# A change to a kernel

A Trainium2 kernel in raw Bass. Each change is traced through the code before it is run; then its result is given, and at the end why.

## The inputs

The reference program's inputs, by name, type and shape:

~~~text
x: float32 [32, 256, 128]
adj: float32 [32, 256, 256]
L0_gnn_epsilon: float32 []
L0_gnn_W1: float32 [128, 512]
L0_gnn_b1: float32 [512]
L0_gnn_rms_weight: float32 [512]
L0_gnn_W2: float32 [512, 128]
L0_gnn_b2: float32 [128]
L0_ffn_W_gat: float32 [128, 16]
L0_ffn_att_src: float32 [4, 4]
L0_ffn_att_dst: float32 [4, 4]
L0_ffn_b_gat: float32 [16]
L0_ffn_ln_gamma: float32 [16]
L0_ffn_ln_beta: float32 [16]
L0_ffn_W1: float32 [4, 128, 256]
L0_ffn_b1: float32 [4, 256]
L0_ffn_W2: float32 [4, 256, 128]
L0_ffn_b2: float32 [4, 128]
L0_ffn_edge_index: int32 [2, 524288]
~~~

## The kernel

This version passes the check below. Parts that the changes do not touch are left out, as marked.

~~~python
from contextlib import ExitStack
import concourse.bass as bass
from concourse import mybir
P = 128
GRAPHS, NODES, D = 32, 256, 128
H = 512
M = GRAPHS * NODES
TILES = M // P
EXPERTS, HEADS, F = 4, 4, 256
HK = HEADS * EXPERTS
EDGES = 524288
ECOLS = EDGES // P
ETILES = ECOLS + TILES
QUARTER = ECOLS // 4
# ... lines 15 to 31 stand in the diff
HC = H // P
FC = EXPERTS * F // P
GROUP, PAIR = 2 * P, 2
ARENA = 8 * OWNED * 2 + OWNED * ROW + 12 * OWNED
GROUPS = M // GROUP
KEPT = GROUPS // 4
EO = EXPERTS * D
BLOCK, SLOTS = 3, 4
BLOCKS = (GROUPS - KEPT) // BLOCK
VECTOR_BLOCKS = BLOCKS - 1
def build(nc, x, adj, eps, W1, b1, rms_w, W2, b2, W_gat, att_src, att_dst, b_gat, ln_g, ln_b,
          We1, be1, We2, be2, edges, out):
    fp32, i32, bf16 = mybir.dt.float32, mybir.dt.int32, mybir.dt.bfloat16
    ALU, ACT, AX = mybir.AluOpType, mybir.ActivationFunctionType, mybir.AxisListType
    ctx = ExitStack()
    with ctx:
        def sb(name, shape, dt=fp32):
            return ctx.enter_context(nc.sbuf_tensor("sb_" + name, shape, dt))
        def pb(name, shape, dt=fp32):
            return ctx.enter_context(nc.psum_tensor("ps_" + name, shape, dt))
        def sem(name):
            return ctx.enter_context(nc.semaphore(name))
        table = nc.dram_tensor("table", [M + 1, ROW], fp32, kind="Internal").ap()
        state = nc.dram_tensor("state", [M + 1, ROW], fp32, kind="Internal").ap()
        ident = sb("ident", [P, P])
        ones = sb("ones", [P, P])
# ... lines 58 to 71 left out
        we1 = sb("we1", [P, EXPERTS, F])
        be1_c = sb("be1_c", [P, FC])
        we2 = sb("we2", [P, FC, D])
        be2_r = sb("be2_r", [P, EO])
# ... lines 76 to 82 stand in the diff
                n = 1
                for k in shape:
                    n *= k
                words = n if dt in (fp32, i32) else (n + 1) // 2
                t = arena[:, take.at:take.at + words]
                take.at += words
                assert take.at <= ARENA, take.at
                t = t if dt == fp32 else t.bitcast(dt)
                letters = "abcd"[:len(shape)]
                if len(shape) > 1:
                    t = t.rearrange(f"p ({' '.join(letters)}) -> p {' '.join(letters)}",
                                    **{c: k for c, k in zip(letters[1:], shape[1:])})
                return t
            take.at = at
            return take
# ... lines 98 to 112 stand in the diff
        take = region(shared)
        xn = take([2, 2, D])
        adjT = take([2, 2, NODES])
        aggT = take([2, NODES])
# ... lines 117 to 119 left out
        assert take.at <= keys_at
        take = region(keys_at + ECOLS)
# ... lines 122 to 125 left out
        take = region(0)
        terms = take([8, OWNED])
        ow = take([2, HEADS, OWNED])
        own = take([OWNED])
        rows = take([OWNED, ROW])
        assert take.at == keys_at + ECOLS
        idxT = take([OWNED], i32)
        dloT = take([OWNED], bf16)
        take.at += OWNED // 2
        parts_at = take.at
        bi = take([OWNED], i32)
        bw = take([8, OWNED])
        def parts_in(at):
            return region(at)([CHUNKS, BATCH, 3, ROW], bf16)
        part_words = CHUNKS * BATCH * 3 * ROW // 2
# ... lines 141 to 147 stand in the diff
        srcs = take([ETILES], i32)
        dsts = take([ETILES], i32)
        take = region(0)
        hh = [take([FC, GROUP]) for _ in range(2)]
        eo = take([2, PAIR, EO])
        assert take.at <= 2 * 8 * OWNED
        eo_back = region(ARENA - SLOTS * BLOCK * PAIR * EO)([SLOTS, BLOCK * PAIR, EO])
        eo_kept = x2nT[:, :].rearrange("p (t c) -> p t c", c=EO)
        iota_lo = sb("iota_lo", [P, P, FB], bf16)
# ... lines 157 to 173 stand in the diff
        mv = sb("mv", [P, 2, 2, 2])
        var = sb("var", [P, 6])
        root = sb("root", [P, 6])
# ... lines 177 to 180 left out
        idx = sb("idx", [P, 2], i32)
# ... lines 182 to 191 left out
        sidx = sb("sidx", [P, 1], i32)
        late = sb("late", [P, 2 * TILES * (ROW + HK)])
        agg = late[:, 0:TILES * ROW].rearrange("p (t c) -> p t c", c=ROW)
        odd = late[0:OWN, TILES * ROW:2 * TILES * ROW].rearrange("p (t c) -> p t c", c=ROW)
        gf = late[:, 2 * TILES * ROW:TILES * (2 * ROW + HK)].rearrange("p (t c) -> p t c", c=HK)
        gw = late[:, TILES * (2 * ROW + HK):].rearrange("p (t c) -> p t c", c=HK)
# ... lines 198 to 203 stand in the diff
                  for k in range(2)]
        hot = [late[:, 2 * TILES * ROW:2 * TILES * ROW + CHUNKS * OWN * BATCH // 2].bitcast(bf16)
               .rearrange("p (c n b) -> p c n b", c=CHUNKS, b=BATCH), hot_over_terms]
        iota_batch = w1[:, 0:OWN * BATCH // 2].bitcast(bf16).rearrange("p (n b) -> p n b", b=BATCH)
# ... lines 208 to 219 left out
        bank_S = ps_four[:, 3, :]
# ... lines 221 to 224 left out
        ps_B = bank_O[:, 2 * D:2 * D + 2 * ROW]
        ps_F = bank_O[:, 0:TILES]
        ps_R, ps_X = bank_S[:, 0:NODES], bank_S[:, NODES:2 * NODES]
# ... lines 228 to 240 stand in the diff
                 "eq_ready", "as_in_psum", "mnew_ready", "ee_ready", "vals_ready", "sum_in_psum", "newrow_ready",
                 "setup_chain", "edge_chain", "gate_chain", "comb_chain", "ln1_stats", "ln1_mv", "ln2_stats",
                 "ln2_mv", "ms_ready", "newton", "root_ready", "rb_in_psum", "rb_ready", "gate_newton", "agg_in",
                 "gates_e", "gates_exp", "gates_ready", "hh_in_psum", "hh_ready", "eo_in_psum", "eo_used",
                 "combined", "others_combined", "sum_chain", "gated", "iota_done", "zero_done"]
# ... lines 246 to 253 stand in the diff
        out_stored = [sem(f"out_stored{p}") for p in range(2)]
        eo_stored = [sem(f"eo_stored{p}") for p in range(2)]
        quarter_loaded = [sem(f"quarter_loaded{k}") for k in range(4)]
        eo_loaded = [sem(f"eo_loaded{k}") for k in range(SLOTS)]
# ... lines 258 to 262 left out
        tab_t = table[0:M, :].rearrange("(g u q) c -> g q u c", u=2, q=P)
        FIRST, LOOP_FROM, LOOP_TO, END = -2, 6, GRAPHS - 2, GRAPHS + 5
        def piped(eng, step):
            for i in range(FIRST, LOOP_FROM):
                step(i, i % 2)
            with eng.Fori(LOOP_FROM // 2, LOOP_TO // 2) as j:
# ... lines 269 to 272 left out
        def on(i, lag):
            return not isinstance(i, int) or 0 <= i - lag < GRAPHS
        def some(eng, semaphore, value, most=GRAPHS):
            if not isinstance(value, int):
# ... lines 277 to 279 left out
        def alone(eng):
            eng.wait_ge(s["pool_const"], 2)
        def half(i, p):
            return (i - p) // 2 if isinstance(i, int) else (i - p) >> 1
        def batch_rows(k):
            return rows.rearrange("p (c n) v -> p c n v", c=CHUNKS)[:, :, k * BATCH:(k + 1) * BATCH, :]
# ... lines 286 to 290 left out
        def _(sp):
# ... lines 292 to 311 left out
                (lnb_r[:, :], ln_b[None, :].to_broadcast([P, HK])),
            ):
                with nc.allow_non_contiguous_dma(reason="small constants"):
# ... lines 315 to 323 stand in the diff
                    some(sp, x_loaded[p], 16 * half(i + 2, p), None)
                    sp.dma_start(xs[:, bass.ds(2 * (i + 2), 2), :], x_t[bass.ds(i + 2, 1), :, :, :][0]).then_inc(x_loaded[p], 16)
                if on(i, -1):
                    some(sp, s["adjT_in_psum"], i)
                    sp.dma_start(adjs[:, q, :, :], adj_t[bass.ds(i + 1, 1), :, :, :][0]).then_inc(adj_loaded[q], 16)
                if on(i, 5):
# ... lines 330 to 338 stand in the diff
                sp.dma_start(a_dst[:, :, :], table[0:M, HEADS:2 * HEADS].rearrange("(t q) c -> q t c", q=P)).then_inc(s["last_loaded"], 16)
            sp.dma_start(last_node[:, :], table[M - 1:M, :].to_broadcast([P, ROW])).then_inc(s["last_loaded"], 16)
            def ostore(g, p):
                sp.wait_ge(s["eo_used"], PAIR * g + PAIR)
                sp.dma_start(out_g[bass.ds(g, 1), :, :][0], eo[:, p, :, :].rearrange("p k c -> p (k c)")).then_inc(eo_stored[p], 16)
            with sp.Fori(0, (GROUPS - KEPT) // 2) as j:
# ... lines 345 to 347 left out
            sp.dma_start(agg[OWN:P, :, :], odd[:, :, :]).then_inc(s["odd_moved"], 16)
            sp.wait_ge(s["redo_ready"], 1)
            again = sp.value_load(redo[0:1, 0:1], min_val=0, max_val=1)
            with sp.If(again > 0):
                sp.wait_ge(s["sorted_over"], 1)
                sp.dma_start(srcs[:, 0:ECOLS], edges[0, :].rearrange("(p c) -> p c", p=P)).then_inc(s["edges_loaded"], 16)
                sp.dma_start(dsts[:, 0:ECOLS], edges[1, :].rearrange("(p c) -> p c", p=P)).then_inc(s["edges_loaded"], 16)
                sp.dma_start(table[M:M + 1, :], zrow[0:1, :]).then_inc(s["state_init"], 16)
                sp.dma_start(state[M:M + 1, :], st0[0:1, :]).then_inc(s["state_init"], 16)
# ... lines 357 to 360 left out
                sp.dma_start(agg[:, :, :], state[0:M, :].rearrange("(t q) c -> q t c", q=P)).then_inc(s["agg_in"], 16)
            def rstore(g, n, signal):
                sp.dma_start(out_t[bass.ds(g, n), :, :, :].rearrange("g q u d -> q g u d"),
                             xs[:, bass.ds(PAIR * g, PAIR * n), :].rearrange("q (g u) d -> q g u d", g=n)).then_inc(signal, 16)
# ... lines 365 to 378 left out
            for p in range(2):
                sp.wait_ge(eo_stored[p], 16 * (GROUPS - KEPT) // 2)
                sp.wait_ge(tb_stored[p], 16 * GRAPHS // 2)
        @block.gpsimd
        def _(pool):
            pool.memset(ident[:, :], 0.0).then_inc(s["const_a"], 1)
            pool.memset(ones[:, :], 1.0).then_inc(s["const_a"], 1)
            pool.wait_ge(s["const_a"], 2)
            pool.affine_select(out=ident[:, :], in_=ident[:, :], compare_op=ALU.not_equal, fill=1.0,
                               base=0, pattern=[[-1, P]], channel_multiplier=1).then_inc(s["pool_const"], 1)
            pool.affine_select(out=lower[:, :], in_=ones[:, :], compare_op=ALU.is_gt, fill=0.0,
                               base=0, pattern=[[-1, P]], channel_multiplier=1).then_inc(s["pool_const"], 1)
# ... lines 391 to 450 stand in the diff
                pool.wait_ge(s["sorted_over"], 1)
                pool.iota(srcs[:, ECOLS:ETILES], pattern=[[P, TILES]], base=0, channel_multiplier=1).then_inc(s["iota_done"], 1)
                pool.iota(dsts[:, ECOLS:ETILES], pattern=[[P, TILES]], base=0, channel_multiplier=1).then_inc(s["iota_done"], 1)
                pool.wait_ge(s["state_init"], 16 * (TILES + 2))
                last_row = pool.to_reg(M)
                def gather(rows, source, column, signal):
                    pool.indirect_dma_start(rows[:, :], None, source, bass.IndirectOffsetOnAxis(ap=idx[:, column:column + 1], axis=0),
                                            bounds_check=last_row, oob_is_err=False).then_inc(signal, 16)
                def edge_tile(t, p):
                    done, indices = pool.to_reg(t + 1), pool.to_reg(2 * t + 2)
                    alone(pool)
                    pool.wait_ge(s["idx_ready"], indices)
                    gather(srow, table, 0, src_in[p])
                    gather(drow, table, 1, dst_in[p])
                    gather(strow, state, 1, state_in[p])
                    alone(pool)
                    pool.wait_ge(s["newrow_ready"], done)
                    pool.indirect_dma_start(state, bass.IndirectOffsetOnAxis(ap=sidx[:, 0:1], axis=0), newrow[:, :], None,
                                            bounds_check=last_row, oob_is_err=False).then_inc(row_stored[p], 16)
                with pool.Fori(0, ETILES // 2) as j:
# ... lines 471 to 482 left out
        def _(pe):
            pe.wait_ge(s["pool_const"], 2)
            pe.wait_ge(s["weights"], 16 * 16)
            def step(i, p):
                q = 1 - p
                if on(i, 0):
                    pe.wait_ge(adj_loaded[p], 16 * half(i, p) + 16)
                    some(pe, s["adjT_ready"], i)
                    for nt in range(2):
                        for mt in range(2):
                            last = nc.tensor.transpose(ps_T[:, mt, nt * P:(nt + 1) * P],
                                                       adjs[:, p, nt, mt * P:(mt + 1) * P], ident[:, :])
                    last.then_inc(s["adjT_in_psum"], 1)
# ... lines 496 to 504 left out
                if on(i, 1):
                    pe.wait_ge(s["aggT_ready"], i)
# ... lines 507 to 509 left out
                    last.then_inc(s["h_in_psum"], 1)
                if on(i, 0):
                    pe.wait_ge(s["xn_ready"], i + 1)
                    pe.wait_ge(s["adjT_ready"], i + 1)
                    some(pe, s["aggT_ready"], i)
# ... lines 515 to 518 left out
                    last.then_inc(s["aggT_in_psum"], 1)
                if on(i, 3):
# ... lines 521 to 523 left out
                    for nt in range(2):
                        nc.tensor.matmul(ps_O[:, nt, :], ones[0:1, :], b2_r[:, :], start=True, stop=False)
# ... lines 526 to 529 left out
                if on(i, 2):
# ... lines 531 to 533 left out
                    for u in range(2):
                        last = nc.tensor.matmul(ps_R[:, u * P:(u + 1) * P], root[:, 2 + u:3 + u].to_broadcast([P, P]),
                                                ident[:, :], start=True, stop=True)
                    last.then_inc(s["rb_in_psum"], 1)
                if on(i, 4):
                    pe.wait_ge(s["x2n_ready"], i - 3)
                    some(pe, s["x2nT_ready"], i - 4)
                    for u in range(2):
                        last = nc.tensor.transpose(ps_X[:, u * P:(u + 1) * P], x2n[:, p, u, :], ident[:, :])
                    last.then_inc(s["x2nT_in_psum"], 1)
                if on(i, 1):
                    pe.wait_ge(s["sq_ready"], i)
                    some(pe, s["ms_ready"], i + 3, None)
                    some(pe, s["aggT_ready"], i + 1)
                    for u in range(2):
                        for c in range(HC):
# ... lines 550 to 555 stand in the diff
                for k in range(2):
                    last = nc.tensor.transpose(halfH[c][:, k * P:(k + 1) * P], bw[:, k, c * P:(c + 1) * P], ident[:, :])
                last.then_inc(s["idx_in_psum"], 1)
            obank = [bank_T[:, :], bank_A[:, :]]
            pe.wait_ge(s["idx_done"], CHUNKS)
            def experts(g, p, outs):
                def counts(b):
                    pe.wait_ge(s["hot_built"], 4 * g + b + 1)
                    for c in range(FB):
                        last = nc.tensor.matmul(ps_F, hot_lo[b % 2][:, :, c], hot_hi[b % 2][:, :, c],
                                                start=(isinstance(g, int) and g + b + c == 0),
                                                stop=(isinstance(g, int) and g == GROUPS - 1 and b == 3 and c == FB - 1))
                    last.then_inc(s["hot_used"], 1)
                more = not isinstance(g, int) or g < GROUPS
                for k in range(PAIR):
                    if more:
                        for e in (2 * k, 2 * k + 1):
                            some(pe, s["hh_ready"], 4 * g + e - 3, None)
                            for c in range(2):
                                last = nc.tensor.matmul(halfH[e][:, c * GROUP:(c + 1) * GROUP], we1[:, e, c * P:(c + 1) * P],
                                                        x2nT[:, bass.ds(g * GROUP, GROUP)], start=True, stop=True)
# ... lines 577 to 591 left out
            with pe.Fori(2, GROUPS // 2 - 1) as j:
# ... lines 593 to 595 left out
            experts(GROUPS - 1, 1, True)
            experts(GROUPS, 0, True)
            pe.wait_ge(s["eo_used"], TILES)
            pe.wait_ge(s["far_added"], 1)
# ... lines 600 to 606 stand in the diff
                    last = nc.tensor.transpose(banks[n % 8][:, c * P:(c + 1) * P], rows[:, c * P:(c + 1) * P, n], ident[:, :])
                last.then_inc(s["terms_in_psum"], 1)
            for k in range(2 * HEADS):
                pe.wait_ge(s["back_ready"], 1)
# ... lines 611 to 613 left out
                for c in range(CHUNKS):
                    last = nc.tensor.transpose(banks[k][:, c * P:(c + 1) * P], wt[:, c * P:(c + 1) * P], ident[:, :])
                last.then_inc(s["back_in_psum"], 1)
            for k in range(P // BATCH):
# ... lines 618 to 621 left out
                for b in range(BATCH):
                    at = b % 4 * 3 * ROW
                    for c in range(CHUNKS):
                        last = nc.tensor.matmul(sums[k % 2][0:OWN, b // 4, at:at + 3 * ROW], hot[k % 2][:, c, :, b],
# ... lines 626 to 629 left out
            with pe.If(again > 0):
                def edge_tile(t, p, j):
                    pe.wait_ge(s["dstf_ready"], t + 1)
                    pe.wait_ge(src_in[p], 16 * j + 16)
                    nc.tensor.matmul(bank_T[:, 0:P], dstf[:, 0:1].to_broadcast([P, P]), ident[:, :], start=True, stop=True)
                    for h in range(HEADS):
                        last = nc.tensor.matmul(halfH[0][:, h * P:(h + 1) * P], srow[:, h:h + 1].to_broadcast([P, P]),
                                                ident[:, :], start=True, stop=True)
                    last.then_inc(s["as_in_psum"], 1)
                    pe.wait_ge(s["vals_ready"], t + 1)
                    nc.tensor.matmul(bank_S[:, 0:ACC], eq[:, :], vals[:, :], start=True, stop=True).then_inc(s["sum_in_psum"], 1)
                with pe.Fori(0, ETILES // 2) as j:
# ... lines 642 to 644 left out
        def _(act):
            for c in range(4):
                act.wait_ge(s["valid_ready"], c + 1)
# ... lines 648 to 653 stand in the diff
                q = 1 - p
                if on(i, 1):
                    act.wait_ge(s["h_in_psum"], i)
                    some(act, s["ss_in_psum"], i - 2)
                    for c in range(HC):
                        last = nc.scalar.activation(sq[:, q, c, :], ps_H[:, q, c, :], ACT.Square, bias=b1_c[:, c:c + 1])
                    last.then_inc(s["sq_ready"], 1)
                if on(i, 0):
                    act.wait_ge(s["aggT_in_psum"], i + 1)
                    some(act, s["h_in_psum"], i - 1)
                    nc.scalar.activation(aggT[:, p, :], ps_A, ACT.Identity).then_inc(s["aggT_ready"], 1)
                if on(i, 2):
# ... lines 666 to 668 left out
                    nc.scalar.activation(rb[:, :], ps_R, ACT.Identity).then_inc(s["rb_ready"], 1)
                if on(i, 4):
                    act.wait_ge(s["x2nT_in_psum"], i - 3)
                    some(act, s["tb_in_psum"], i - 5)
                    nc.scalar.activation(x2nTc[:, p, :], ps_X, ACT.Identity)
                    nc.scalar.activation(x2nT[:, bass.ds((i - 4) * NODES, NODES)], ps_X,
                                         ACT.Identity).then_inc(s["x2nT_ready"], 1)
                if on(i, 2):
                    act.wait_ge(s["u_ready"], i - 1)
                    some(act, s["o_in_psum"], i - 3)
                    for c in range(HC):
                        last = nc.scalar.activation(ss[:, p, c, :], uu[:, p, c, :], ACT.Silu, scale=rms_c[:, c:c + 1])
                    last.then_inc(s["s_ready"], 1)
            piped(act, step)
            def experts(g, p):
                some(act, s["eo_in_psum"], 2 * g - 2, None)
                for e in range(EXPERTS):
                    act.wait_ge(s["hh_in_psum"], 4 * g + e + 1)
                    for c in range(2):
                        last = nc.scalar.activation(hh[p][:, 2 * e + c, :], halfH[e][:, c * GROUP:(c + 1) * GROUP], ACT.Gelu,
                                                    bias=be1_c[:, 2 * e + c:2 * e + c + 1])
# ... lines 690 to 692 left out
            with act.Fori(1, GROUPS // 2) as j:
                experts(2 * j, 0)
                experts(2 * j + 1, 1)
            for n in range(8):
                act.wait_ge(s["terms_in_psum"], n + 1)
                nc.scalar.activation(terms[:, n, :], banks[n][:, 0:OWNED], ACT.Identity).then_inc(s["terms_ready"], 1)
            act.wait_ge(s["exp_in"], 1)
            nc.scalar.activation(terms[:, 0:HEADS, :], terms[:, 0:HEADS, :], ACT.Exp).then_inc(s["exp_done"], 1)
            for k in range(HEADS, 2 * HEADS):
                act.wait_ge(s["back_in_psum"], k + 1)
                nc.scalar.activation(rows[:, :, k], banks[k][:, 0:OWNED], ACT.Identity).then_inc(s["weights_back"], 1)
            for k in range(HEADS):
                nc.scalar.activation(rows[:, :, k], banks[k][:, 0:OWNED], ACT.Identity).then_inc(s["maxima_back"], 1)
            act.wait_ge(s["maxima_back"], HEADS)
            act.wait_ge(s["vals_made"], 1)
            def hi(k):
                if k >= 3:
                    act.wait_ge(s["agg_in_psum"], k - 2)
                nc.scalar.activation(parts[k % 3][:, :, :, 0, :], batch_rows(k), ACT.Identity).then_inc(s["hi_ready"], 1)
            hi(0)
            hi(1)
            for k in range(P // BATCH):
                act.wait_ge(s["rem_ready"], k + 1)
                nc.scalar.activation(parts[k % 3][:, :, :, 1, :], batch_rows(k), ACT.Identity).then_inc(s["mid_ready"], 1)
                if k + 2 < P // BATCH:
                    hi(k + 2)
            act.wait_ge(s["merge_in"], 1)
            nc.scalar.activation(agg[:, :, 0:HEADS], agg[:, :, 0:HEADS], ACT.Exp)
            nc.scalar.activation(far_e[:, :, :], far_e[:, :, :], ACT.Exp).then_inc(s["merge_exp"], 1)
            act.wait_ge(s["redo_ready"], 1)
# ... lines 723 to 741 left out
        def _(dve):
            V = nc.vector
            prep_n = [0]
            def plink(ins):
                prep_n[0] += 1
                ins.then_inc(s["prep"], 1)
                dve.wait_ge(s["prep"], prep_n[0])
            w = [work[:, k, :] for k in range(3)]
            for c in range(4):
                dve.wait_ge(quarter_loaded[c], 32)
                at = slice(c * QUARTER, (c + 1) * QUARTER)
                kc = keys.rearrange("p g n -> p (g n)")[:, at].bitcast(i32)
                sc_, dc, vc = src[:, at], dst[:, at], valid[:, c, :]
                V.tensor_scalar(vc, dc, float(M), None, ALU.is_lt).then_inc(s["valid_ready"], 1)
                dve.wait_ge(s["valid_ready"], c + 1)
                plink(V.scalar_tensor_tensor(w[1], sc_, float(M - 1), vc, ALU.is_lt, ALU.mult))
                V.tensor_tensor(w[0], sc_, w[1], ALU.mult)
                plink(V.tensor_tensor(w[2], vc, w[1], ALU.subtract))
                plink(V.scalar_tensor_tensor(w[2], dc, float(K_FAR), w[2], ALU.add, ALU.mult))
                V.scalar_tensor_tensor(dc, dc, float(K_REAL), w[1], ALU.add, ALU.mult)
                plink(V.tensor_tensor(w[2].bitcast(i32), w[2], w[0], ALU.add))
                plink(V.scalar_tensor_tensor(kc, dc, 13, w[2].bitcast(i32), ALU.logical_shift_left, ALU.bitwise_or))
            sorts = [0]
            def top(sources, outs, passes):
                for n in range(passes):
                    marks = []
                    for x_, o in zip(sources, outs):
                        V.max(o[:, 8 * n:8 * n + 8], x_).then_inc(s["sorted_"], 1)
                        sorts[0] += 1
                        marks.append(sorts[0])
                    for x_, o, mark in zip(sources, outs, marks):
                        dve.wait_ge(s["sorted_"], mark)
                        V.match_replace(x_, o[:, 8 * n:8 * n + 8], x_, 0.0).then_inc(s["sorted_"], 1)
                        sorts[0] += 1
                    dve.wait_ge(s["sorted_"], sorts[0])
            def take_keys(first, past):
                for g in range(0, ECOLS // SEG, 4):
                    top([keys[:, g + u, :] for u in range(4)], [lev1[:, g + u, first:past] for u in range(4)], (past - first) // 8)
            take_keys(0, REAL1)
            first_real = 2.0 ** -125
            assert K_REAL << 13 == 1 << 24
            plink(V.scalar_tensor_tensor(real1, lev1[:, :, 0:REAL1], first_real, lev1[:, :, 0:REAL1], ALU.is_ge, ALU.mult))
# ... lines 784 to 806 stand in the diff
                ins.then_inc(s["setup_chain"], 1)
                dve.wait_ge(s["setup_chain"], setup[0])
            dve.wait_ge(s["weights"], 16 * 16)
            dve.wait_ge(s["pool_const"], 2)
            link1(V.memset(epsI[:, :], 0.0))
            for k in (0, 3):
                link1(V.tensor_scalar(epsI[:, k * P:(k + 1) * P], ident[:, :], eps_c[:, 0:1], None, ALU.mult))
# ... lines 814 to 821 left out
            def mean_var(k, n, src, stats, mvs):
# ... lines 823 to 825 left out
                alone(dve)
# ... lines 827 to 830 left out
            def rsqrt(name, v, y, w, scratch, count, fillers=()):
# ... lines 832 to 838 left out
                chain(V.tensor_scalar(y.bitcast(i32), v.bitcast(i32), 1, None, ALU.logical_shift_right))
                V.tensor_scalar(w, v, -0.5, None, ALU.mult)
                chain(V.tensor_scalar(y.bitcast(i32), y.bitcast(i32), -1.0, float(0x5F3759DF), ALU.mult, ALU.add))
# ... lines 842 to 847 left out
                assert n[0] == NEWTON_LINKS and not fillers
# ... lines 849 to 852 left out
            def step(i, p):
                q = 1 - p
                peeled = isinstance(i, int)
                if on(i, 0):
                    dve.wait_ge(s["adjT_in_psum"], i + 1)
                    if peeled:
                        some(dve, s["aggT_in_psum"], i - 1)
                    V.tensor_tensor(adjT[:, p, :, :].rearrange("p a b -> p (a b)"), bank_T[:, :], epsI[:, :], ALU.add).then_inc(s["adjT_ready"], 1)
# ... lines 861 to 876 left out
                        V.tensor_copy(tb[:, q, :, :], ps_B.rearrange("p (u c) -> p u c", u=2)).then_inc(s["tb_ready"], 1)
# ... lines 878 to 907 left out
                if on(i, -1):
                    if peeled:
                        some(dve, s["aggT_in_psum"], i)
                    for u in range(2):
                        last = V.tensor_scalar(xn[:, q, u, :], tiles(i + 1)[u], mv[:, q, u, 0:1], root[:, u:u + 1], ALU.subtract, ALU.mult)
                    last.then_inc(s["xn_ready"], 1)
                if on(i, 3):
                    xg = xs[:, bass.ds(2 * (i - 3), 2), :]
# ... lines 916 to 924 left out
                if on(i, 3):
                    alone(dve)
                    dve.wait_ge(s["x1_ready"], i - 2)
                    mean_var("ln2", i - 2, tiles(i - 3), st2, mv2[:, q, :, :])
            piped(dve, step)
            def slink(ins):
                own_n[0] += 1
# ... lines 932 to 938 stand in the diff
            top([blev1[:, GROUP_B2 * u:GROUP_B2 * (u + 1), :].rearrange("p a b -> p (a b)") for u in range(4)],
                [blev2[:, u * KEEP_B2:(u + 1) * KEEP_B2] for u in range(4)], KEEP_B2 // 8)
            slink(V.tensor_copy(blev2[:, 4 * KEEP_B2:4 * KEEP_B2 + OWN], self_keys[:, :].bitcast(fp32)))
            index, dlo, self_, nself, empty, lastw, nlast, tmp = (bw[:, k, :] for k in range(8))
            for c in range(CHUNKS):
                at = slice(c * P, (c + 1) * P)
                top([blev2], [own[:, at]], P // 8)
                ki = own[:, at].bitcast(i32)
                V.tensor_scalar(bi[:, at], ki, 13, None, ALU.logical_shift_right)
                slink(V.tensor_scalar(index[:, at].bitcast(i32), ki, M - 1, None, ALU.bitwise_and))
                V.tensor_scalar(tmp[:, at], bi[:, at], -float(K_REAL + M - 1), None, ALU.add)
                slink(V.tensor_scalar(self_[:, at], index[:, at].bitcast(i32), float(M - 1), None, ALU.is_equal))
                V.tensor_scalar(bi[:, at], bi[:, at], OWN - 1, None, ALU.bitwise_and)
                slink(V.tensor_tensor(tmp[:, at], tmp[:, at], self_[:, at], ALU.mult))
                V.tensor_copy(dlo[:, at], bi[:, at])
                V.tensor_tensor(index[:, at], index[:, at].bitcast(i32), tmp[:, at], ALU.add).then_inc(s["own_ready"], 1)
                dve.wait_ge(s["idx_in_psum"], c + 1)
                V.tensor_copy(dloT[:, at], halfH[c][:, P:2 * P])
                V.tensor_copy(idxT[:, at], halfH[c][:, 0:P]).then_inc(s["idx_done"], 1)
            slink(V.tensor_scalar(empty, own, 0.0, None, ALU.is_equal))
            V.reduce_sum(count[:, 0:1], empty, AX.X)
            slink(V.tensor_scalar(nself, self_, -1.0, 1.0, ALU.mult, ALU.add))
            V.memset(lastw[:, OWNED - 1:OWNED], 1.0)
            slink(V.tensor_copy(lastw[:, 0:OWNED - 1], self_[:, 1:OWNED]))
            slink(V.tensor_scalar(nlast, lastw, -1.0, 1.0, ALU.mult, ALU.add))
            take_keys(REAL1, KEEP1)
            k1 = lev1.rearrange("p a b -> p (a b)").bitcast(i32)
            V.tensor_scalar(far_i, k1, P - 1, None, ALU.bitwise_and).then_inc(s["far_taken"], 1)
            dve.wait_ge(s["far_taken"], 1)
            plink(V.tensor_copy(far_lo[:, :], far_i))
            plink(V.tensor_scalar(far_i, k1, 7, None, ALU.logical_shift_right))
            plink(V.tensor_scalar(far_hi[:, :], far_i, -float(K_FAR >> 7), None, ALU.add))
            obank = [bank_T[:, :], bank_A[:, :]]
            def hot_block(b, k):
                if not isinstance(b, int) or b < FARCOLS // FB:
                    some(dve, s["hot_used"], b - 1, None)
                    V.tensor_tensor(hot_lo[k], far_lo[:, bass.ds(b * FB, FB)].unsqueeze(1).to_broadcast([P, P, FB]),
                                    iota_lo[:, :, :], ALU.is_equal)
                    V.tensor_tensor(hot_hi[k], far_hi[:, bass.ds(b * FB, FB)].unsqueeze(1).to_broadcast([P, OWN, FB]),
                                    iota_lo[:, 0:OWN, :], ALU.is_equal).then_inc(s["hot_built"], 1)
            def hots(g):
                for k in range(PAIR):
                    hot_block(4 * g + 2 * k + 2, 0)
                    if not isinstance(g, int) or g > 0:
# ... lines 983 to 1010 left out
            dve.wait_ge(s["hot_used"], 4 * GROUPS)
            V.tensor_copy(far[:, :], ps_F).then_inc(s["far_added"], 1)
            dve.wait_ge(s["far_added"], 1)
            dve.wait_ge(s["valid_counted"], 4)
# ... lines 1015 to 1018 left out
            V.tensor_scalar(count[:, 3:4], count[:, 3:4], float(OWN - OWNED), None, ALU.add).then_inc(s["diff_ready"], 1)
            dve.wait_ge(s["total_in_psum"], 1)
            V.tensor_scalar(redo[:, :], bank_S[:, 0:1], 0.5, None, ALU.is_gt).then_inc(s["redo_ready"], 1)
# ... lines 1022 to 1095 left out
            dve.wait_ge(s["odd_moved"], 16)
# ... lines 1097 to 1100 left out
            V.tensor_tensor(far_e[:, :, :], far_e[:, :, :], a_dst[:, :, :], ALU.subtract).then_inc(s["merge_in"], 1)
            dve.wait_ge(s["merge_exp"], 1)
# ... lines 1103 to 1112 left out
            dve.wait_ge(s["redo_ready"], 1)
            again = dve.value_load(redo[0:1, 0:1], min_val=0, max_val=1)
            with dve.If(again > 0):
                V.memset(signal[:, :], 0.0).then_inc(s["sorted_over"], 1)
                dve.wait_ge(s["edges_loaded"], 32)
                V.tensor_scalar(srcs[:, 0:ECOLS], srcs[:, 0:ECOLS], M - 1, None, ALU.min).then_inc(s["edges_ready"], 1)
                V.tensor_scalar(dsts[:, 0:ECOLS], dsts[:, 0:ECOLS], M, None, ALU.min).then_inc(s["edges_ready"], 1)
# ... lines 1120 to 1122 left out
                def edge_tile(t, p, j):
# ... lines 1124 to 1129 left out
                    V.tensor_copy(idx[:, 0:1], srcs[:, bass.ds(t, 1)]).then_inc(s["idx_ready"], 1)
                    V.tensor_copy(idx[:, 1:2], dsts[:, bass.ds(t, 1)]).then_inc(s["idx_ready"], 1)
                    V.tensor_copy(dstf[:, :], dsts[:, bass.ds(t, 1)]).then_inc(s["dstf_ready"], 1)
                    dve.wait_ge(s["dstf_ready"], t + 1)
                    dve.wait_ge(s["as_in_psum"], t + 1)
                    V.tensor_scalar(eq[:, :], bank_T[:, 0:P], dstf[:, 0:1], None, ALU.is_equal).then_inc(s["eq_ready"], 1)
# ... lines 1136 to 1140 left out
                    for signal in (src_in, dst_in, state_in):
                        dve.wait_ge(signal[p], 16 * j + 16)
# ... lines 1143 to 1219 left out
            for b in range(VECTOR_BLOCKS):
                first = b * BLOCK * PAIR
# ... lines 1222 to 1252 left out
~~~

## The check

Each version is built for the chip and then run in the instruction-level simulator with its race detector on. The run must end, and the outputs must be finite and agree with the reference within bounds. A version can fail by a data race, a semaphore race, a deadlock, NaN or inf, wrong values, a read of memory that it has not written, or a refusal by the build. The simulator fills memory that was never written with NaN and refuses most reads of bytes that still belong to an earlier tile.

## Change 1, to the kernel above

~~~diff
--- before.py
+++ after.py
@@ -15,17 +15,14 @@
 ROW = 2 * HEADS + HK
 OWN = M // P
 SEG, KEEP1, REAL1, GROUP2, KEEP2, SENT = 128, 56, 24, 4, 56, 320
-CELL = 16
-BKEYS = P * CELL
+LIST, WINDOW = 480, 16
+BKEYS = P * WINDOW
 SEG_B, KEEP_B1, GROUP_B2, KEEP_B2, OWNED = 128, 40, 4, 104, 384
 CHUNKS = OWNED // P
 BATCH = 16
 K_REAL, K_FAR = 2048, 1 << 23
-SEND = 10
-PART = 80
 FARCOLS = (ECOLS // SEG) * KEEP1
 FB = 14
-GATHER = 16
 ACC = HEADS + HK
 LN_EPS, RMS_EPS = 1e-5, 1e-6
 LOW = -1e30
@@ -76,7 +73,7 @@
         xs = sb("xs", [P, TILES, D])
         x2nT = sb("x2nT", [P, M])
         outputs = nc.dram_tensor("outputs", [(GROUPS - KEPT) * P, PAIR * EO], fp32, kind="Internal").ap()
-        bkeys = nc.dram_tensor("bkeys", [P * BKEYS, 1], i32, kind="Internal").ap()
+        lists = nc.dram_tensor("lists", [P * LIST, 1], i32, kind="Internal").ap()
         arena = sb("arena", [P, ARENA])
         def region(at):
             def take(shape, dt=fp32):
@@ -98,15 +95,16 @@
         src = x2nT[:, 0:ECOLS].bitcast(i32)
         dst = x2nT[:, ECOLS:2 * ECOLS].bitcast(i32)
         take = region(0)
-        sent = take([SENT])
-        where = take([SENT], i32)
+        sent = take([LIST])
+        owner_i = take([448], i32)
+        owner = take([448])
+        sign_out = take([448])
         adjs = take([2, 2, NODES])
         shared = take.at
         work = take([3, QUARTER])
         valid = take([4, QUARTER])
         real1 = take([ECOLS // SEG, REAL1])
         lev2 = take([ECOLS // SEG // GROUP2, KEEP2])
-        rank_w = take([5, SENT])
         keys_at = 8 * OWNED * 2 + OWNED + OWNED * ROW - ECOLS
         assert take.at <= keys_at
         keys = region(keys_at)([ECOLS // SEG, SEG])
@@ -141,7 +139,6 @@
         parts = [parts_in(parts_at), parts_in(parts_at + part_words), parts_in(8 * OWNED)]
         hot_over_terms = region(0)([CHUNKS, OWN, BATCH], bf16)
         take = region(0)
-        bk = take([BKEYS])
         blev1 = take([BKEYS // SEG_B, KEEP_B1])
         blev2 = take([BKEYS // SEG_B // GROUP_B2 * KEEP_B2 + OWN])
         take = region(0)
@@ -157,17 +154,16 @@
         far_lo = sb("far_lo", [P, FARCOLS], bf16)
         far_hi = sb("far_hi", [P, FARCOLS], bf16)
         iota_own = sb("iota_own", [P, OWN])
-        bzeros = sb("bzeros", [P, 256], i32)
         self_keys = sb("self_keys", [P, OWN], i32)
-        place0 = sb("place0", [P, 1])
+        owner_mid = sb("owner_mid", [P, P])
+        owner_low = sb("owner_low", [P, 1], i32)
+        list_base = sb("list_base", [1, P])
+        above = sb("above", [P, P])
+        window_at = sb("window_at", [P, P], i32)
         far = sb("far", [P, TILES])
         valid_n = sb("valid_n", [P, 4])
         count = sb("count", [P, 4])
         last_node = sb("last_node", [P, ROW])
-        stage_k = sb("stage_k", [P, 2, SEND], i32)
-        stage_w = sb("stage_w", [P, 2, SEND], i32)
-        stage_i = sb("stage_i", [P, 2, GATHER], i32)
-        stage_r = sb("stage_r", [P, 2, GATHER, ROW])
         redo = sb("redo", [P, 1], i32)
         signal = sb("signal", [P, 1])
         st = sb("st", [P, 2, 6])
@@ -198,6 +194,7 @@
         lev1 = late[:, 0:FARCOLS].rearrange("p (g n) -> p g n", n=KEEP1)
         counted = late[:, 2 * FARCOLS:2 * FARCOLS + QUARTER]
         far_i = late[:, FARCOLS:2 * FARCOLS].bitcast(i32)
+        bk = late[:, FARCOLS:FARCOLS + BKEYS]
         half_block = P * FB // 2
         hot_lo = [late[:, k * half_block:(k + 1) * half_block].bitcast(bf16).rearrange("p (n c) -> p n c", c=FB) for k in range(2)]
         hot_hi = [late[:, (4 + k) * half_block // 2:(5 + k) * half_block // 2].bitcast(bf16).rearrange("p (n c) -> p n c", c=FB)
@@ -228,13 +225,13 @@
         halfH = [ps_H[:, k, 2 * j:2 * j + 2, :].rearrange("p a b -> p (a b)") for k in range(2) for j in range(2)]
         sums = [ps_H[:, :, :, :].rearrange("p a b n -> p (a b n)").rearrange("p (g w) -> p g w", g=4), ps_four[:, :, :]]
         banks = [bank_T[:, :], bank_A[:, :]] + halfH + [bank_O[:, :], bank_S[:, :]]
-        names = ["valid_ready", "valid_counted", "prep", "sorted_", "sent_ready", "bzero", "iotas", "hot_built",
-                 "hot_used", "far_added", "merge_in", "merge_exp", "bk_loaded", "own_prep", "own_ready",
+        names = ["valid_ready", "valid_counted", "prep", "sorted_", "sent_ready", "owners_ready", "above_counted", "above_in_psum", "windows_ready", "list_pad", "iotas", "hot_built",
+                 "hot_used", "far_added", "merge_in", "merge_exp", "lists_stored", "windows_in", "rows_in", "own_prep", "own_ready",
                  "idx_in_psum", "idx_done", "far_taken", "last_loaded", "terms_in_psum", "terms_ready",
                  "exp_in", "exp_done", "back_ready", "back_in_psum", "weights_back", "maxima_back", "vals_made",
                  "hots_built", "hi_ready", "rem_ready", "mid_ready", "lo_ready", "agg_in_psum", "agg_out",
-                 "odd_moved", "diff_ready", "total_in_psum", "redo_ready", "staged_k", "staged_i", "rows_moved",
-                 "bk_clear", "xn_ready", "adjT_in_psum", "adjT_ready", "aggT_in_psum", "aggT_ready", "h_in_psum",
+                 "odd_moved", "diff_ready", "total_in_psum", "redo_ready",
+                 "xn_ready", "adjT_in_psum", "adjT_ready", "aggT_in_psum", "aggT_ready", "h_in_psum",
                  "sq_ready", "ss_in_psum", "u_ready", "s_ready", "o_in_psum", "x1_ready", "x2n_ready",
                  "x2nT_in_psum", "x2nT_ready", "tb_in_psum", "tb_ready", "weights", "const_a", "wcat_ready",
                  "state_init", "pool_const", "edges_loaded", "edges_ready", "sorted_over", "idx_ready", "dstf_ready",
@@ -246,8 +243,6 @@
         s = {n: sem(n) for n in names}
         x_loaded = [sem(f"x_loaded{p}") for p in range(2)]
         adj_loaded = [sem(f"adj_loaded{p}") for p in range(2)]
-        scattered = [sem(f"scattered{p}") for p in range(2)]
-        gathered = [sem(f"gathered{p}") for p in range(2)]
         tb_stored = [sem(f"tb_stored{p}") for p in range(2)]
         src_in, dst_in, state_in, row_stored = ([sem(f"{n}{p}") for p in range(2)]
                                                 for n in ("src_in", "dst_in", "state_in", "row_stored"))
@@ -315,9 +310,6 @@
                     sp.dma_start(to, of).then_inc(s["weights"], 16)
                 n += 1
             assert n == 16
-            sp.wait_ge(s["bk_clear"], 1)
-            for k in range(8):
-                sp.dma_start(bkeys.rearrange("(p c) one -> p (c one)", p=P)[:, k * 256:(k + 1) * 256], bzeros[:, :]).then_inc(s["bzero"], 16)
             def step(i, p):
                 q = 1 - p
                 if on(i, -2):
@@ -330,9 +322,6 @@
                     sp.wait_ge(s["tb_ready"], i - 4)
                     sp.dma_start(tab_t[bass.ds(i - 5, 1), :, :, :][0], tb[:, q, :, :]).then_inc(tb_stored[q], 16)
             piped(sp, step)
-            for p in range(2):
-                sp.wait_ge(scattered[p], 16 * SENT // 2)
-            sp.dma_start(bk, bkeys.rearrange("(p c) one -> p (c one)", p=P).bitcast(fp32)).then_inc(s["bk_loaded"], 16)
             for p in range(2):
                 sp.wait_ge(tb_stored[p], 16 * GRAPHS // 2)
             with nc.allow_non_contiguous_dma(reason="four columns of the table"):
@@ -391,60 +380,31 @@
             pool.memset(zrow[:, :], 0.0).then_inc(s["zero_done"], 1)
             pool.memset(st0[:, 0:HEADS], LOW).then_inc(s["zero_done"], 1)
             pool.memset(st0[:, HEADS:ROW], 0.0).then_inc(s["zero_done"], 1)
-            pool.memset(bzeros[:, :], 0).then_inc(s["bk_clear"], 1)
             pool.iota(iota_lo[:, :, :], pattern=[[1, P], [0, FB]], base=0, channel_multiplier=0, allow_small_or_imprecise_dtypes=True).then_inc(s["iotas"], 1)
             pool.iota(iota_own[:, :], pattern=[[1, OWN]], base=0, channel_multiplier=0, allow_small_or_imprecise_dtypes=True).then_inc(s["iotas"], 1)
-            pool.iota(place0[:, :], pattern=[[0, 1]], base=0, channel_multiplier=CELL, allow_small_or_imprecise_dtypes=True).then_inc(s["iotas"], 1)
+            pool.iota(owner_mid[:, :], pattern=[[-2, P]], base=-2 * (K_REAL // OWN) - 1, channel_multiplier=0, allow_small_or_imprecise_dtypes=True).then_inc(s["iotas"], 1)
+            pool.iota(owner_low[:, :], pattern=[[0, 1]], base=K_REAL << 13, channel_multiplier=OWN << 13).then_inc(s["iotas"], 1)
+            pool.iota(list_base[:, :], pattern=[[2 * LIST, P]], base=448, channel_multiplier=0, allow_small_or_imprecise_dtypes=True).then_inc(s["iotas"], 1)
             pool.iota(self_keys[:, :], pattern=[[1 << 13, OWN]], base=(K_REAL << 13) + M - 1, channel_multiplier=OWN << 13).then_inc(s["iotas"], 1)
-            last_place = pool.to_reg(P * BKEYS - 1)
-            pool.wait_ge(s["bzero"], 8 * 16)
-            def send(j, p, n):
-                pool.wait_ge(s["sent_ready"], (n >> 2) + 1)
-                if not isinstance(n, int):
-                    pool.wait_ge(scattered[p], 16 * SEND * n)
-                pool.tensor_copy(stage_k[:, p, :], sent.bitcast(i32)[:, bass.ds(j * SEND, SEND)]).then_inc(s["staged_k"], 1)
-                pool.tensor_copy(stage_w[:, p, :], where[:, bass.ds(j * SEND, SEND)]).then_inc(s["staged_k"], 1)
-                both = pool.to_reg(2 * j + 2)
-                alone(pool)
-                pool.wait_ge(s["staged_k"], both)
-                for c in range(SEND):
-                    pool.indirect_dma_start(bkeys, bass.IndirectOffsetOnAxis(ap=stage_w[:, p, c:c + 1], axis=0), stage_k[:, p, c:c + 1], None,
-                                            bounds_check=last_place, oob_is_err=False).then_inc(scattered[p], 16)
-            send(0, 0, 0)
-            send(1, 1, 0)
-            with pool.Fori(1, SENT // SEND // 2) as j:
-                send(2 * j, 0, j)
-                send(2 * j + 1, 1, j)
+            last_window = pool.to_reg(P * LIST - WINDOW)
+            alone(pool)
+            pool.wait_ge(s["lists_stored"], 16)
+            pool.wait_ge(s["windows_ready"], 1)
+            for p in range(P):
+                pool.indirect_dma_start(bk.bitcast(i32)[:, p * WINDOW:(p + 1) * WINDOW], None, lists,
+                                        bass.IndirectOffsetOnAxis(ap=window_at[:, p:p + 1], axis=0),
+                                        bounds_check=last_window, oob_is_err=False).then_inc(s["windows_in"], 16)
             last_source = pool.to_reg(M - 1)
             for p in range(2):
                 pool.wait_ge(tb_stored[p], 16 * GRAPHS // 2)
-            def fetch(j, p, n):
-                pool.wait_ge(s["idx_done"], (n >> 2) + 1)
-                pool.tensor_copy(stage_i[:, p, :], idxT[:, bass.ds(j * GATHER, GATHER)]).then_inc(s["staged_i"], 1)
-                one = pool.to_reg(j + 1)
-                alone(pool)
-                pool.wait_ge(s["staged_i"], one)
-                for c in range(GATHER):
-                    pool.indirect_dma_start(stage_r[:, p, c, :], None, table[0:M, :], bass.IndirectOffsetOnAxis(ap=stage_i[:, p, c:c + 1], axis=0),
-                                            bounds_check=last_source, oob_is_err=False).then_inc(gathered[p], 16)
-            def move(j, p, n):
-                pool.wait_ge(gathered[p], 16 * GATHER * (n + 1))
-                pool.tensor_copy(rows[:, bass.ds(j * GATHER, GATHER), :], stage_r[:, p, :, :]).then_inc(s["rows_moved"], 1)
-                pool.wait_ge(s["rows_moved"], j + 1)
-            fetch(0, 0, 0)
-            fetch(1, 1, 0)
-            BEFORE_KEYS = (OWNED * ROW - ECOLS) // (ROW * GATHER) // 2
-            assert (2 * BEFORE_KEYS - 2) * GATHER * ROW <= OWNED * ROW - ECOLS
-            for first, past in ((1, BEFORE_KEYS), (BEFORE_KEYS, OWNED // GATHER // 2)):
-                if first > 1:
+            free_rows = (OWNED * ROW - ECOLS) // ROW
+            for j in range(OWNED):
+                if j % P == 0:
+                    pool.wait_ge(s["idx_done"], j // P + 1)
+                if j == free_rows:
                     pool.wait_ge(s["far_taken"], 1)
-                with pool.Fori(first, past) as j:
-                    move(2 * j - 2, 0, j - 1)
-                    fetch(2 * j, 0, j)
-                    move(2 * j - 1, 1, j - 1)
-                    fetch(2 * j + 1, 1, j)
-            move(OWNED // GATHER - 2, 0, OWNED // GATHER // 2 - 1)
-            move(OWNED // GATHER - 1, 1, OWNED // GATHER // 2 - 1)
+                pool.indirect_dma_start(rows[:, j, :], None, table[0:M, :], bass.IndirectOffsetOnAxis(ap=idxT[:, j:j + 1], axis=0),
+                                        bounds_check=last_source, oob_is_err=False).then_inc(s["rows_in"], 16)
             pool.wait_ge(s["redo_ready"], 1)
             again = pool.value_load(redo[0:1, 0:1], min_val=0, max_val=1)
             with pool.If(again > 0):
@@ -550,6 +510,10 @@
                             last = nc.tensor.matmul(ps_Q[:, u:u + 1], sq[:, q, c, u * P:(u + 1) * P], ones[:, 0:1],
                                                     start=(c == 0), stop=(c == HC - 1))
                     last.then_inc(s["ss_in_psum"], 1)
+            pe.wait_ge(s["above_counted"], P)
+            pe.wait_ge(s["iotas"], 6)
+            nc.tensor.matmul(bank_S[:, 0:P], above[:, :], ident[:, :], start=True, stop=False)
+            nc.tensor.matmul(bank_S[:, 0:P], ones[0:1, :], list_base[:, :], start=False, stop=True).then_inc(s["above_in_psum"], 1)
             piped(pe, step)
             for c in range(CHUNKS):
                 pe.wait_ge(s["own_ready"], c + 1)
@@ -600,7 +564,7 @@
             pe.wait_ge(s["diff_ready"], 1)
             nc.tensor.matmul(bank_S[:, 0:1], ones[:, :], count[:, 3:4], start=True, stop=True).then_inc(s["total_in_psum"], 1)
             pe.wait_ge(s["redo_ready"], 1)
-            pe.wait_ge(s["rows_moved"], OWNED // GATHER)
+            pe.wait_ge(s["rows_in"], 16 * OWNED)
             pe.wait_ge(s["idx_done"], CHUNKS)
             for n in range(2 * HEADS):
                 for c in range(CHUNKS):
@@ -648,6 +612,18 @@
                 if c:
                     act.wait_ge(s["valid_counted"], c)
                 nc.scalar.activation(counted, valid[:, c, :], ACT.Identity, accum_out=valid_n[:, c:c + 1]).then_inc(s["valid_counted"], 1)
+            act.wait_ge(s["owners_ready"], 1)
+            act.wait_ge(s["iotas"], 6)
+            for o in range(P):
+                if o:
+                    act.wait_ge(s["above_counted"], o)
+                nc.scalar.activation(sign_out, owner, ACT.Sign, bias=owner_mid[:, o:o + 1], scale=2.0,
+                                     accum_out=above[:, o:o + 1]).then_inc(s["above_counted"], 1)
+            act.wait_ge(s["sent_ready"], 1)
+            act.wait_ge(s["list_pad"], 1)
+            act.dma_start(lists.rearrange("(p c) one -> p (c one)", p=P), sent.bitcast(i32)).then_inc(s["lists_stored"], 16)
+            act.wait_ge(s["above_in_psum"], 1)
+            nc.scalar.activation(window_at[:, :], bank_S[:, 0:P], ACT.Identity, scale=0.5).then_inc(s["windows_ready"], 1)
             act.wait_ge(s["weights"], 16 * 16)
             act.wait_ge(s["pool_const"], 2)
             def step(i, p):
@@ -784,23 +760,13 @@
             for g in range(0, 8, 4):
                 top([real1[:, GROUP2 * (g + u):GROUP2 * (g + u + 1), :].rearrange("p a b -> p (a b)") for u in range(4)],
                     [lev2[:, g + u, :] for u in range(4)], KEEP2 // 8)
-            owner, same, rank, place, bad = (rank_w[:, k, :] for k in range(5))
-            V.memset(same[:, 0:1], 0.0)
-            dve.wait_ge(s["iotas"], 4)
-            for k in range(SENT // PART):
-                first, past = k * PART, (k + 1) * PART
-                at, new = slice(first, past), slice(max(first, 1), past)
-                top([lev2.rearrange("p a b -> p (a b)")], [sent[:, at]], PART // 8)
-                plink(V.tensor_scalar(where[:, at], sent[:, at].bitcast(i32), 19, None, ALU.logical_shift_right))
-                plink(V.tensor_scalar(owner[:, at], where[:, at], -float(K_REAL // OWN), None, ALU.add))
-                V.tensor_scalar(bad[:, at], owner[:, at], 0.0, float(1 << 22), ALU.is_lt, ALU.mult)
-                plink(V.tensor_tensor(same[:, new], owner[:, new], owner[:, new.start - 1:past - 1], ALU.is_equal))
-                plink(V.tensor_tensor_scan(rank[:, 0:past], same[:, 0:past], same[:, 0:past], 0.0, ALU.mult, ALU.add))
-                plink(V.tensor_scalar(place[:, at], rank[:, at], CELL - 0.5, float(1 << 22), ALU.is_gt, ALU.mult))
-                V.tensor_tensor(bad[:, at], bad[:, at], rank[:, at], ALU.add)
-                plink(V.scalar_tensor_tensor(place[:, at], owner[:, at], float(BKEYS), place[:, at], ALU.mult, ALU.add))
-                plink(V.tensor_tensor(place[:, at], place[:, at], bad[:, at], ALU.add))
-                V.tensor_scalar(where[:, at], place[:, at], place0[:, 0:1], None, ALU.add).then_inc(s["sent_ready"], 1)
+            found = lev2.rearrange("p a b -> p (a b)")
+            plink(V.tensor_scalar(owner_i, found.bitcast(i32), 19, None, ALU.logical_shift_right))
+            V.tensor_copy(owner, owner_i).then_inc(s["owners_ready"], 1)
+            V.memset(sent[:, SENT:LIST], 0.0).then_inc(s["list_pad"], 1)
+            top([found], [sent], SENT // 8)
+            dve.wait_ge(s["sorted_"], sorts[0])
+            V.tensor_copy(signal[:, :], sent[:, 0:1]).then_inc(s["sent_ready"], 1)
             setup = [0]
             def link1(ins):
                 setup[0] += 1
@@ -932,7 +898,9 @@
                 ins.then_inc(s["own_prep"], 1)
                 dve.wait_ge(s["own_prep"], own_n[0])
             own_n = [0]
-            dve.wait_ge(s["bk_loaded"], 16)
+            dve.wait_ge(s["windows_in"], 16 * P)
+            dve.wait_ge(s["iotas"], 6)
+            slink(V.scalar_tensor_tensor(bk, bk, owner_low[:, 0:1].bitcast(fp32), bk, ALU.is_ge, ALU.mult))
             segs = bk.rearrange("p (g n) -> p g n", n=SEG_B)
             for g in range(0, BKEYS // SEG_B, 4):
                 top([segs[:, g + u, :] for u in range(4)], [blev1[:, g + u, :] for u in range(4)], KEEP_B1 // 8)
~~~

### Trace

**Step 1. Hunks in order.**
- Constants: `LIST, WINDOW = 480, 16`; `BKEYS = P * WINDOW` = 2048 as before; `SEND`, `PART` and `GATHER` go.
- DRAM: `bkeys` becomes `lists`, [61440, 1] i32.
- Arena region 0: `sent` grows to 480; `owner_i`, `owner`, `sign_out` (448 each) are new; `where` and `rank_w` go, so `adjs` and `shared` move up.
- `bk` leaves the arena for `late[:, FARCOLS:FARCOLS + BKEYS]`; `blev1` now starts at 0.
- New SBUF tensors: `owner_mid`, `owner_low`, `list_base`, `above`, `window_at`. The stages and `bzeros` go.
- Semaphore names change; `scattered` and `gathered` go.
- SP loses the zero stores and the `bk` load.
- Pool: new iotas, 128 window gathers, 384 direct row gathers.
- PE: two matmuls into `bank_S` before the pipeline; `rows_in` replaces `rows_moved`.
- ACT: 128 Sign passes, the list store, the window conversion.
- DVE: ranking replaced by owners and one sort; later a filter over `bk`.

**Step 2. Arena sums.** 480 + 3·448 = 1824, `adjs` to 2848 = `shared`. `work` 3072 gives 5920, `valid` 4096 gives 10016, `real1` 768 gives 10784, `lev2` 448 gives 11232. `keys_at` = 6144 + 384 + 9216 − 4096 = 11648, so that region fits. The pipeline region from `shared` has lines 117 to 119 left out; its assert cannot be formed exactly. With three arrays of 2048 words it would end near 11040. Standalone growth is 513 words against about 1097 removed, so space shrinks.

**Step 3. Does `bk` in `late` hit live data?** `FARCOLS` = 32·56 = 1792. `lev1` is 0..1792, `bk` 1792..3840, `far_i` 1792..3584, `counted` 3584..4608. So `bk` overlaps `counted` by 256 words. The ACT writes of `counted` come before its `windows_ready` increment on the same FIFO engine, and Pool waits for `windows_ready` before gathering. `far_i` and the hot tiles are written by DVE after its `bk` reads, with `slink` and `sorted_` waits between. `lev1`, still needed by the second `take_keys`, ends at 1792 and is untouched.

**Step 4. Region 0 reuse.** `blev1` 640 words and `blev2` 480 words end at 1120, over `sent`, `owner_i` and part of `owner`. Is anyone still reading them? The store of `sent` ends before `lists_stored` 16, which Pool awaits before the gathers; DVE awaits `windows_in` 2048. Sign reads of `owner` precede `windows_ready`. Both chains close. The first `adjs` load needs no wait: 1824..2848 has no early tenant.

**Step 5. `shared` moves relative to `lev2`.** Pipeline tiles may cover `lev2`. Its last reader is the DVE sort, and ACT starts the pipeline only after `sent_ready`; DVE is past it by its own `sorted_` waits. ACT reads `owner`, which lies below `shared`. `valid` was read by ACT before its pipeline, and the DVE writes reaching that high need ACT products first.

**Step 6. DVE block.** `plink` orders `owner_i` before `tensor_copy(owner, owner_i)`. Then 40 passes of `top` fill columns 0..319, each awaiting `sorted_`; the memset fills 320..479 with `list_pad`. The final copy reads `sent[:, 0:1]` after the last `sorted_` value, so `sent_ready` 1 covers the whole list. The `match_replace` on `found` changes `lev2` only after the shift has finished. `sent` is wholly written when the DMA reads 480 columns.

**Step 7. Owner arithmetic.** A real key is (2048 + dst) << 13 with low bits, so key >> 19 is 32 + dst // 64. Bias column o is −2o − 65. For owner o: 2(32+o) − 2o − 65 = −1; for o+1: +1; for an empty slot: −65 − 2o. The sign is never zero. The sum is above − (448 − above) = 2·above − 448. For o = 127 the bias is −319, the key owner 159 gives −1, count 0. Each pass waits for the previous one, so `sign_out` has no unordered rewrite. Does `accum_out` need a cleared target? `above` is never cleared. `valid_n` is used in this way too, though whether a memset precedes it may lie in left-out lines. The Trainium skill, on the activation tables, describes an accumulator in the engine that sums results along the free dimension, written out as an output; no seed from SBUF is named.

**Step 8. The matmuls.** Output [o, p] is above[p, o] plus 960p + 448, by `ones[0:1, :]` with K = 1. The total is 2·above + 960p, at most 122368 + 448 in size, exact in fp32; scale 0.5 gives 480p + above. For p = 127, above at most 448: 61408 ≤ 61440 − 16 = 61424, inside the bound. A window from 448 ends at 464 < 480, inside its own list. Start True then False in one bank fits the accumulation rule stated by the Trainium skill on PSUM. Both operands are ready: PE awaits `above_counted` 128, and `iotas` 6.

**Step 9. `iotas` count.** `iota_lo`, `iota_own`, `owner_mid`, `owner_low`, `list_base`, `self_keys`: six. Each printed wait asks for all six, so no partial ordering is presumed.

**Step 10. `bank_S` reuse.** ACT reads it for `window_at`; PE's first printed writer is `ps_R` at i = 2. By then PE has awaited `aggT_ready`, raised by ACT after that read in FIFO order. The location of `ps_Q` is left out; its write at i = 1 likewise waits for `aggT_ready` and `sq_ready`. At i = 0 only `ps_T` and the aggregation banks are written before such a wait.

**Step 11. Is there a cycle?** ACT waits DVE (`owners_ready`, `sent_ready`), which need no pipeline. PE waits ACT's 128 counts and Pool's iotas. ACT then waits PE's single increment. Pool then waits ACT. DVE reaches the pipeline independently as far as printed; lines 814 to 821 are left out. Pool's pipeline waits are only `tb_stored`, and none of the printed pipeline waits needs its gathers.

**Step 12. Gathers.** For p = 0, 64, 127 the destinations are `bk` columns 0..15, 1024..1039, 2032..2047: all 2048 columns filled. Source `lists` has one element per row, while the destination has sixteen. Index 480p + above needs a scale of one element, which this shape gives, and the run length must come from the destination. Whether the builder takes it so is not shown; this is a remaining risk. DVE awaits the full 16·128, so the shared semaphore is read only at its total. The DMA page of the skill makes only a full count safe, which holds here.

**Step 13. Filter.** `owner_low` on partition o is (32+o) << 19, read as positive fp32; bit order equals value order, and keys from 2^24 up are normal numbers. Window entries start at owner o or lower, and `is_ge` drops the lower ones; zeros stay zero. The in-place operands coincide exactly. More than 16 for one owner are dropped, the same cell size as before, with the count test for redo.

**Step 14. Row gathers.** `free_rows` = 5120 // 24 = 213. Row 212 ends at 6528 + 5112 = 11640 ≤ 11648. Row 213 waits `far_taken`, raised after the last `take_keys`. j = 0, 128, 256 wait `idx_done` 1, 2, 3; DVE writes later `idxT` columns, disjoint from those being read. PE awaits 16·384 = 6144. Rows cover old pipeline tiles, dead once `tb_stored` and `idx_done` hold. `hh` and `eo` end at 6144, below `rows`.

**Step 15. Weighing.** No unordered pair, cycle or unwritten read was found. The riskiest new access is the 16-wide gather from the one-wide `lists`; its ordering closes with `pool.wait_ge(s["lists_stored"], 16)` and its range with `last_window`, leaving the shape reading open. Next are the int32 ACT output and the uncleared `above`. The forecast is that the version passes, with a refusal by the build or wrong values as the likeliest alternatives.

Verdict before the run: it passes the check (chance of passing: 76 in 100).

### Result

The version failed with a data race.

~~~text
RaceCondition: Single-core race (core 0)
WRITE(sb_arena) without proper synchronization with prior op READ(sb_arena) that updates tb_stored0 to 256, but this WRITE only waited on tb_stored0 >= 240. The prior op is SDMA packets on HWDGE queue of SP (qSPDynamicHW) engines 0,1,2,3,4,5,6,7,8,9,10,11,12,13,14,15 (#118 on engine 0).
Prior Instruction I-194 :  SP DMACopy wait:S[tb_ready]>=31 out=[dt.float32@table_set+184320:[[24, 128], [3072, 2], [1, 24]]] in=[dt.float32@sb_arena_set+18816:[[19968, 128], [24, 2], [1, 24]]] queue=qSPDynamicHW mode=Copy oob_is_err=True cce_op=AluOpType.bypass single_packet=False ant_dge_precooked=True  update:S[tb_stored0]+=16
Current Instruction I-6184 : DVE TensorCopy out=[dt.float32@sb_arena_set+18816:[[19968, 128], [1, 383]]] in=[dt.float32@sb_arena_set+17665:[[19968, 128], [1, 383]]]  update:S[own_prep]++1
~~~

## Trying a fix

The DVE write of 383 words from arena word 18816 is `lastw[:, 0:OWNED - 1]`: `bi` starts at 16512, `bw` at 16896, and plane 5 adds 1920. The input, 17665, is `self_[:, 1:OWNED]`. SP's prior store reads `tb` at those words and raises `tb_stored0` from 240 to 256; DVE has waited only for 240. Formerly DVE waited for `bk_loaded`. That load followed the `tb` stores on SP's queue, and within a ring its later writes came after their reads. The change replaced this wait with `windows_in`, raised by Pool's gathers, which start without `tb_stored`. The repair can make DVE wait for the final count, 256, of both semaphores, since the other `tb` half likely lies just above. Beside `windows_in` this precedes every such write; Pool already has these waits before its row gathers.

~~~diff
--- before.py
+++ after.py
@@ -900,4 +900,6 @@
             own_n = [0]
             dve.wait_ge(s["windows_in"], 16 * P)
+            for p in range(2):
+                dve.wait_ge(tb_stored[p], 16 * GRAPHS // 2)
             dve.wait_ge(s["iotas"], 6)
             slink(V.scalar_tensor_tensor(bk, bk, owner_low[:, 0:1].bitcast(fp32), bk, ALU.is_ge, ALU.mult))
~~~

Each `tb_stored` semaphore receives 16 stores of 16, so 256 is its last value and orders every `tb` read before `lastw` is written. No cycle arises: SP's stores need `tb_ready`, which DVE has raised before leaving its pipeline, and no space is added. The window gathers have already run ahead of the reported instruction. A fault may still hide in the 384 direct row gathers, the left-out tiles or the final values, so passing is likely but not certain. Chance of passing: 80 in 100.

The patched version passed the check.

The patched version passes the simulator check, which confirms the two added waits; it was not run on a chip. They cure the fault: DVE now awaits the stores' end before the bytes change. The change stays whole. Given up is the overlap of the `bk` filter and first sorts with the last `tb` stores; the waits could stand later, before the writes to `bi` and `bw`. That `tb`'s other half needs its wait rests on left-out lines.

## Why change 1 failed

The deciding rule, from the DMA page of the Trainium skill, is that the read of a DMA on an HWDGE queue, such as SP's, is known to be over only at its semaphore's full count, or, on each engine that carries it, once a later packet on the same ring has completed its write. Before the change the second held: both transfers spread over all 16 engines, and the load's full count covered the store's reads. On a chip nothing orders the pair either, though long sorting precedes the copy; harm is possible there and was not tried.

The trace in hindsight. The forecast was wrong. Step 14 came nearest: "Rows cover old pipeline tiles, dead once `tb_stored` and `idx_done` hold". That wait belongs to Pool and guards Pool's gathers into `rows`; it was never asked what DVE waits for before writing `bi` and `bw`, which lie over pipeline tiles in the region from `keys_at + ECOLS`. Step 4 followed DVE's new gate only for region 0, and step 11 looked at Pool's `tb_stored` waits for a cycle only.

The removed `dve.wait_ge(s["bk_loaded"], 16)` was not paired with what it had ordered. The exact place of `tb` is in left-out lines, yet no printed DVE wait covered the last stores of either parity. Step 15's "No unordered pair" is therefore false. The open risks of steps 7 and 12, the uncleared `above` and the gather shape, did not fail: the patched version keeps both.

To carry over. When a load is moved to another queue or its completion wait is replaced, list what the old wait also implied about earlier DMAs on the old queue. Then check that each engine that reuses their source buffers is still ordered after the reads of the last store, by its full count or by another chain, and not only after those of the one needed for double buffering.
